# A change to a kernel

A Trainium2 kernel in Tile. Each change is traced through the code before it is run; then its result is given, and at the end why.

## The inputs

From the reference program:

~~~python
kernel_name = 'mk_flamingo_gated_d1_seqx_r4_f1fa02'
~~~

The reference program's inputs, by name, type and shape:

~~~text
x: float32 [4, 512, 512]
ctx_2048: float32 [4, 512, 512]
g_xattn: float32 [1]
g_ffn: float32 [1]
L0_xattn_ln_w: float32 [512]
L0_xattn_ln_b: float32 [512]
L0_xattn_wq: float32 [2048, 512]
L0_xattn_wq_scale: float32 []
L0_xattn_q_in_scale: float32 [512]
L0_xattn_wqx: float32 [2048, 512]
L0_xattn_wqx_scale: float32 []
L0_xattn_qx_in_scale: float32 [512]
L0_xattn_wk: float32 [1024, 512]
L0_xattn_wk_scale: float32 []
L0_xattn_k_in_scale: float32 [512]
L0_xattn_wv: float32 [1024, 512]
L0_xattn_wv_scale: float32 []
L0_xattn_v_in_scale: float32 [512]
L0_xattn_w_kv_x: float32 [2048, 512]
L0_xattn_qln_w: float32 [128]
L0_xattn_qln_b: float32 [128]
L0_xattn_kln_w: float32 [128]
L0_xattn_kln_b: float32 [128]
L0_xattn_qxln_w: float32 [128]
L0_xattn_qxln_b: float32 [128]
L0_xattn_kxln_w: float32 [128]
L0_xattn_kxln_b: float32 [128]
L0_xattn_wproj: float32 [512, 4096]
L0_xattn_proj_w_scale: float32 []
L0_xattn_proj_in_scale: float32 []
L0_xattn_proj_smooth: float32 [4096]
L0_ffn_w_gate_up: float32 [4096, 512]
L0_ffn_w_down: float32 [512, 2048]
~~~

## The kernel

This version passes the check below. Parts that the changes do not touch are left out, as marked.

~~~python
from contextlib import ExitStack
from functools import partial
import concourse.bass as bass
import concourse.tile as tile
from concourse import mybir
from concourse.masks import make_identity
from concourse._compat import with_exitstack
F32 = mybir.dt.float32
F16 = mybir.dt.float16
BF16 = mybir.dt.bfloat16
U16 = mybir.dt.uint16
AF = mybir.ActivationFunctionType
ALU = mybir.AluOpType
AX = mybir.AxisListType
PSUM = bass.MemoryType.PSUM
DRAM = bass.MemoryType.DRAM
B, S, H = 4, 512, 512
G, HPG, D = 8, 2, 128
NIC = H // 128
NT = S // 128
NCH = 2 * G * HPG
F = 2048
EPS = 1e-5
MAGIC = 1.5 * 2.0**23
ROUND7 = 1.5 * 2.0**30
FP8_TOP = 448.0 / 256.0
# ... lines 27 to 53 stand in the diff
    "td": [2, 2, 2, 0],
# ... lines 55 to 63 stand in the diff
    def __init__(self, tc, engine):
        self.tc, self.engine = tc, engine
    def __getattr__(self, name):
        f = getattr(self.engine, name)
        def call(*args, **kw):
            ins = f(*args, **kw)
            if self.on[0]:
                self.tc.keep_in_program_order(ins)
            return ins
        return call
@with_exitstack
def flamingo_kernel(
# ... lines 76 to 84 left out
    wall: bass.AP,
    qk_wb: bass.AP,
    smooth: bass.AP,
    wproj: bass.AP,
    wgu: bass.AP,
    wdn: bass.AP,
    out: bass.AP,
# ... lines 92 to 104 stand in the diff
    v.memset(ones, 1.0)
    ident16 = const.tile([128, 128], F16, name="ident16")
    v.tensor_copy(ident16, ident)
    mhalf = const.tile([128, 2, 3], F32, name="mhalf")
    v.memset(mhalf, -0.5)
    mhalf4 = const.tile([128, NT], F32, name="mhalf4")
    v.memset(mhalf4, -0.5)
    warm = const.tile([128, 1], F32, name="warm")
    sc.activation(warm, mhalf4[:, 0:1], AF.Exp)
    pp_p = ctx.enter_context(tc.tile_pool(name="pp_p", bufs=1, space=PSUM))
    keep = ctx.enter_context(ExitStack())
    xap = keep.enter_context(tc.tile_pool(name="xap", bufs=4))
    ptp = keep.enter_context(tc.tile_pool(name="ptp", bufs=3))
    attn = ctx.enter_context(ExitStack())
    pp_o = keep.enter_context(tc.tile_pool(name="pp_o", bufs=1, space=PSUM))
    zp = attn.enter_context(tc.tile_pool(name="zp", bufs=2))
    wfp = attn.enter_context(tc.tile_pool(name="wfp", bufs=4))
    def load_x(b):
        zs = []
        for tt in range(NT):
            xt = zp.tile([128, H], F32, name="xt", tag="xt", bufs=4)
            sy.dma_start(out=xt, in_=x[b * S + tt * 128 : b * S + tt * 128 + 128])
            zs.append(xt)
        return zs
    icol = const.tile([128, 4, NIC], F32, name="icol")
    sc.dma_start(out=icol, in_=in_cols)
    x_tiles = {0: load_x(0)}
    scl = const.tile([128, 8], F32, name="scl")
    sc.dma_start(out=scl[:, 0:6], in_=scales.broadcast_to((128, 6)))
    lnwb = const.tile([128, 2, NIC], F32, name="lnwb")
    sc.dma_start(out=lnwb, in_=ln_wb)
    def load_w(ty, g, ic, queue):
        wf = wfp.tile([128, 512], F32, name="wf")
        queue.dma_start(out=wf, in_=wall[ty, g, :, ic])
        return wf
# ... lines 140 to 145 stand in the diff
    sy.dma_start(out=smo, in_=smooth)
    tg = const.tile([128, 2], F32, name="tg")
    gk, hk, ck = [const.tile([128, 2, 128], F32, name=n) for n in ("gk", "hk", "ck")]
    cb = const.tile([128, 2], F32, name="cb")
    wmax = const.tile([128, 4], F32, name="wmax")
    rwmax = const.tile([128, 4], F32, name="rwmax")
    rs = const.tile([128, 4, NIC], F32, name="rs")
    lnq = const.tile([128, 2, 4, NIC], F32, name="lnq")
    sw = const.tile([128, 2, NIC, 3], F32, name="sw")
    swv = const.tile([128, 2, NIC], F32, name="swv")
    cs = const.tile([128, 4], F32, name="cs")
    rcs = const.tile([128, 4], F32, name="rcs")
    epsv = const.tile([128, 2, 2, 3], F32, name="epsv")
    rsm = const.tile([128, NCH], F32, name="rsm")
# ... lines 160 to 163 left out
    def consts_first():
        m4 = const.tile([128, 4], F32, name="m4")
        v.tensor_reduce(m4, icol, AX.X, ALU.max)
        mt = pp_o.tile([128, S], F32, name="mt", tag="po", bufs=1)
        pe.transpose(mt[0:4, 0:128], m4, ident)
        v.reciprocal(rs, icol)
        yield
        mx = const.tile([4, 1], F32, name="mx4")
        v.tensor_reduce(mx, mt[0:4, 0:128], AX.X, ALU.max)
        v.tensor_scalar(rs, rs, 2.0**-8, None, ALU.mult)
        dg = const.tile([4, 4], F32, name="dg")
        v.tensor_scalar(dg, ident[0:4, 0:4], mx, None, ALU.mult)
        pe.matmul(mt[:, 128:132], ones[0:4, :], dg, start=True, stop=True)
        yield
        v.tensor_copy(wmax, mt[:, 128:132])
        yield
        v.reciprocal(rwmax, wmax)
        yield
        for dst, t in (
            (sw[:, 0, :, 0], 0),
            (sw[:, 0, :, 1], 0),
            (sw[:, 0, :, 2], 1),
            (swv[:, 0], 2),
        ):
            v.tensor_scalar(dst, icol[:, t], rwmax[:, t : t + 1], None, ALU.mult)
    def consts_ln():
        for i in range(2):
# ... lines 191 to 208 stand in the diff
        rt = pp_o.tile([128, S], F32, name="rt", tag="po", bufs=1)
# ... lines 210 to 222 stand in the diff
        gp.tensor_tensor(hk, qb, kb, ALU.mult)
        v.tensor_reduce(cb, hk, AX.X, ALU.add)
        gp.tensor_tensor(hk, qw, kb, ALU.mult)
        h0 = const.tile([128, 2, 1], F32, name="h0")
        gp.tensor_copy(h0, hk[:, :, 0:1])
        gp.tensor_tensor(hk, hk, h0.broadcast_to((128, 2, 128)), ALU.subtract)
    def consts_gates():
        sc.activation(tg, gt, AF.Tanh)
        v.tensor_scalar(psc, psc, tg[:, 0:1], 256.0, ALU.mult, ALU.mult)
    wsum = const.tile([128, 48], F32, name="wsum")
    with attn as ph:
        wqp = ph.enter_context(tc.tile_pool(name="wqp", bufs=4))
        qkp = ph.enter_context(tc.tile_pool(name="qkp", bufs=3))
        n_blocks = [0]
        vp = ph.enter_context(tc.tile_pool(name="vp", bufs=1))
        v_tiles = [vp.tile([128, NT, 132], F32, name=f"vv{i}") for i in range(4)]
        for t in v_tiles:
            gp.memset(t[:, :, 128:130], 1.0)
        nk = ph.enter_context(tc.tile_pool(name="nk", bufs=1))
        z_tiles = [nk.tile([128, 3, 2, 128], F32, name=f"z{i}") for i in range(2)]
        for t in z_tiles:
            gp.memset(t[:, 0:2, :, 0:1], 1.0)
# ... lines 245 to 251 stand in the diff
        xa = {}
        wts = {}
# ... lines 254 to 357 stand in the diff
                    sy.dma_start(out=c, in_=ctxT[b, ic * 128 : ic * 128 + 128])
                    cf.append(c)
                return t_, cf
            for b in range(B):
# ... lines 362 to 414 stand in the diff
                self.qk = qkp.tile([128, NT // 2, 7, 2, 128], F16, name="qk")
                self.v = v_tiles[n_blocks[0] % 4]
                n_blocks[0] += 1
        class Pair:
            def __init__(self, k):
# ... lines 420 to 426 stand in the diff
                    self.ps = [pp_p.tile([128, 512], F32, name="ps_p", tag=f"pp{i}") for i in range(2)]
# ... lines 428 to 442 stand in the diff
                                pe.matmul(
# ... lines 444 to 451 stand in the diff
                    jk = zp.tile([128, 128], F32, name="jk", tag="jk", bufs=2)
                    sc.activation(
                        jk,
                        self.ps[i][:, s * 128 : s * 128 + 128],
                        AF.Square,
                        accum_out=self.ss[:, i, 0, s : s + 1],
                    )
            def var(self, i):
                ss = self.ss[:, i]
                v.scalar_tensor_tensor(
                    ss[:, 1], ss[:, 0], 1.0 / 128, epsv[:, self.ty, 0], ALU.mult, ALU.add
                )
                gp.tensor_tensor(ss[:, 2], ss[:, 1], mhalf[:, 0], ALU.pow)
            def vals(self, i):
                sc.copy(self.v[:, self.pr * 2 + i, 0:128], self.ps[i][:, 384:512])
            def out(self, i):
                ty, ps, z, r = self.ty, self.ps[i], self.z[:, :, i], self.ss[:, i, 2]
                for s in range(2):
                    sc.activation(
                        z[:, s, 1:128], ps[:, s * 128 + 1 : s * 128 + 128], AF.Copy, scale=r[:, s : s + 1]
                    )
                y, j = [zp.tile([128, 128], F32, name=n, tag=n, bufs=2) for n in ("y", "yj")]
                k = ps[:, 256:384]
                v.scalar_tensor_tensor(y, k, r[:, 2:3], gk[:, ty], ALU.mult, ALU.mult)
                v.scalar_tensor_tensor(
                    j, k, r[:, 2:3], ck[:, ty], ALU.mult, ALU.mult, accum_out=self.acc[:, i]
                )
                v.scalar_tensor_tensor(z[:, 2], y, y[:, 0:1], hk[:, ty], ALU.subtract, ALU.add)
            def split(self, low=None):
                z, hl = self.z, hl_tiles[self.k % 2]
                gp.tensor_tensor(
                    z[:, 2, :, 0:1], self.acc, cb[:, self.ty : self.ty + 1].broadcast_to((128, 2, 1)), ALU.add
                )
                sc.copy(hl[:, 0:3], z)
                gp.tensor_copy(hl[:, 6, :, 1:128], z[:, 2, :, 1:128])
                (low or gp).tensor_tensor(hl[:, 3:6], z, hl[:, 0:3], ALU.subtract)
            def turn(self):
                hl = hl_tiles[self.k % 2]
                so.dma_start_transpose(
                    self.qk[:, self.pr].rearrange("p c i q -> p (c i) q"),
                    hl.rearrange("p c i d -> p (c i d)"),
                )
        class Unit:
            def __init__(self, blk, j):
                self.blk, self.j = blk, j
                self.pt = ptp.tile([128, 2, NT, 256], F32, name="pt")
                self.ob = cp.tile([128, NT, 128], BF16, name="ob", bufs=3)
                self.ps, self.po = {}, {}
            def scores(self, h):
                qk, j = self.blk.qk, self.j
                ps = self.ps[h] = pp_s.tile([128, NT, 256], F32, name="ps_s")
                for t in range(NT):
                    for n, (kc, qc) in enumerate(((2, j), (5, j))):
                        pe.matmul(
# ... lines 506 to 510 left out
                            skip_group_check=True,
# ... lines 512 to 525 left out
            def shift(self, h):
                self.nm = sm.tile([128, 2], F16, name="nm", bufs=4)
                v.tensor_reduce(self.nm, self.mt, AX.X, ALU.max, negate=True)
# ... lines 529 to 532 left out
            def shift_mm(self, h):
                qk, ps = self.blk.qk, self.ps[h]
                for t in range(NT):
                    pe.matmul(
# ... lines 537 to 541 left out
                        skip_group_check=True,
# ... lines 543 to 545 left out
            def pv(self, h):
                vv, pt = self.blk.v, self.pt
                po = self.po[h] = pp_o.tile([128, 2, 132], F32, name="po", tag="po", bufs=1)
                for i in range(2):
                    for t in range(NT):
                        pe.matmul(
# ... lines 552 to 556 left out
                            skip_group_check=True,
                        )
            def evac(self, h):
                blk, po = self.blk, self.po.pop(h)
# ... lines 561 to 580 left out
            def turn_out(self):
                self.ot = cp.tile([128, NT, 128], F16, name="ot", bufs=2)
                so.dma_start_transpose(self.ot, self.oh.rearrange("p t d -> p (t d)"))
            def store(self):
                blk = self.blk
                c = blk.ty * 16 + blk.g * 2 + self.j
                sc.dma_start(out=cat_d[blk.b][:, :, c].rearrange("t d q -> d t q"), in_=self.ot)
        def weights(groups):
            todo = [(ty, g, ic) for ty, g in groups for ic in range(NIC)]
            got = []
            def load():
                if todo:
                    got.append(load_w(*todo.pop(0), sc))
            load()
            yield
# ... lines 596 to 608 stand in the diff
            for i in range(49):
                if wt is not None:
                    sc.activation(wt, wt, AF.Abs, accum_out=wsum[:, i - 1 : i])
                if i < 48:
                    src = (wgu if i < 32 else wdn).rearrange("p a b -> p (a b)")
                    wt = zp.tile([128, 512], F32, name="wt", tag="xt", bufs=4)
                    sc.dma_start(out=wt, in_=src[:, i % 32 * 512 : i % 32 * 512 + 512])
                yield
        def run(gen):
            if gen is not None:
                for _ in gen:
                    pass
        order = [(0, int(cfg["ord"][i]), int(cfg["ord"][i + 1])) for i in range(0, len(cfg["ord"]), 2)]
# ... lines 622 to 624 left out
        def pair_block(k):
            m = k // 2
            if m not in blocks:
                blocks[m] = Block(*order[m])
            return blocks[m]
        n_steps = 2 * len(order)
        groups = [(ty, g) for ty in range(2) for g in range(G)]
        n_self = 2 * G * B
        def go(gen, n=1):
            for _ in range(n):
                next(gen, None)
        plan = {}
        def put(gen, point, n=1):
            plan.setdefault(point, []).append((gen, n))
        LEAD = 9
        def background(point):
            for gen, n in plan.pop(point, ()):
                go(gen, n)
        units = {}
        turned = []
        split = []
        tiles = [[], [], []]
        def together(a, b):
            a, b = iter(a), iter(b)
            live = True
            while live:
                live = next(a, 0) is None
                live = (next(b, 0) is None) or live
        def half(n):
            return (units[n // 2], n % 2) if 0 <= n < 2 * n_steps else (None, 0)
# ... lines 655 to 661 stand in the diff
                background(5 * s + 2 * h + LEAD)
                w1, w2, w3 = [x.pop(0) if x else None for x in tiles]
                if u0:
                    u0.scores(h0)
                    u0.top(h0)
                if w2:
                    w2[0].out(w2[1])
                    tiles[2].append(w2)
                if w1:
                    w1[0].sq(w1[1])
                if u2:
                    u2.pv(h2)
                if u0:
                    u0.top_turn()
                    u0.shift(h0)
                    u0.shift_put(h0)
                if split:
                    split.pop().turn()
                if w1:
                    w1[0].vals(w1[1])
                if u1:
                    u1.shift_mm(h1)
                    u1.exps(h1)
                if w1:
# ... lines 686 to 693 stand in the diff
                if h == 0 and u3:
                    run(u3.quant())
                    u3.turn_out()
                    turned.append(units.pop((n - 3) // 2))
                    if len(turned) > 1:
# ... lines 699 to 778 stand in the diff
        for b in range(B):
            s = 5 * (n_self - 10 + 3 * b)
            put(c, s - 1)
            for i in cfg["cp"]:
                put(c, s + i)
        w = abs_sums()
        for s in range(n_self + 4, n_steps):
            put(w, 5 * s + 3)
        consts_gates()
        wp = [None] * 3
        cats, early = {}, {}
        def load_cat(i):
            if i in (0, 1):
                pool, tag = wqp, "wq"
            else:
                pool, tag = (ptp, "pt") if (i - 2) % 4 else (xap, "xa")
            cats[i] = pool.tile([128, NCH, 128], F16, name="cat", tag=tag)
            sy.dma_start(out=cats[i], in_=cat_d[i // NT][i % NT])
        def proj2_mm(ps, t, chunks=range(NCH)):
            for c in chunks:
# ... lines 799 to 813 stand in the diff
                wp[i] = xap.tile([128, 12, H], F16, name="wp", tag="xa")
                n = min(12, NCH - 12 * i)
                gp.dma_start(out=wp[i][:, 0:n], in_=wproj[:, 12 * i : 12 * i + n])
            if to_go == 9:
# ... lines 818 to 820 left out
            if to_go == 4:
                load_cat(2)
                early.update({i: pp_p.tile([128, 512], F32, name="ps_p", tag=f"pp{i}") for i in range(2)})
            for i, chunks in cfg["early"].get(str(to_go), ()):
                proj2_mm(early[i], i, range(*chunks))
        for point in sorted(plan):
# ... lines 827 to 830 left out
        Ordered.on[0] = False
    with ExitStack() as ph:
        ffp = ph.enter_context(tc.tile_pool(name="ffp", bufs=1, side="right"))
        x1p = ph.enter_context(tc.tile_pool(name="x1p", bufs=2, side="right"))
        sm = ph.enter_context(tc.tile_pool(name="sm2", bufs=4, side="right"))
        stg = ph.enter_context(ExitStack())
        wtp = stg.enter_context(tc.tile_pool(name="wtp", bufs=cfg["wb"], side="right"))
        pj = ph.enter_context(tc.tile_pool(name="pj", bufs=2, space=PSUM, side="right"))
# ... lines 839 to 916 left out
        Ordered.on[0] = bool(cfg["o2"])
        k = 0
        for _ in range(cfg["wb"]):
            load_wt()
        tiles, terns = [], []
# ... lines 922 to 941 left out
        Ordered.on[0] = False
# ... lines 943 to 997 left out
_OUTS = [((B * S, H), "float32")]
# ... lines 999 to 1005 left out
    wall = np.stack(
        [
            np.concatenate([rows(w) for w in ws], axis=3)
            for ws in (
                (p["wq"].reshape(G, HPG * D, H), p["wk"].reshape(G, D, H), p["wv"].reshape(G, D, H)),
                (p["wqx"].reshape(G, HPG * D, H), kvx[0], kvx[1]),
# ... lines 1012 to 1033 left out
def kernel(**inputs):
# ... lines 1035 to 1041 left out
    for i, a in enumerate(_layout(inputs)):
        a = _np.ascontiguousarray(a)
        arrays[f"in_{i}_dram"] = a
        args.append(nc.dram_tensor(f"in_{i}_dram", a.shape, _mybir.dt.from_np(a.dtype), kind="ExternalInput").ap())
    for i, (shape, dtype) in enumerate(_OUTS):
        dt = _mybir.dt.from_np(_np.dtype(dtype))
        args.append(nc.dram_tensor(f"out_{i}_dram", shape, dt, kind="ExternalOutput").ap())
# ... lines 1049 to 1051 left out
    got = tuple(r.results[0][f"out_{i}_dram"] for i in range(len(_OUTS)))
    return got[0].reshape(B, S, H)
~~~

## The check

Each version is built for the chip and then run in the instruction-level simulator with its race detector on. The run must end, and the outputs must be finite and agree with the reference within bounds. A version can fail by a data race, a semaphore race, a deadlock, NaN or inf, wrong values, a read of memory that it has not written, or a refusal by the build. The simulator fills memory that was never written with NaN and refuses most reads of bytes that still belong to an earlier tile. Tile gives a tile its slot at its first write; tiles of one tag take their slots in the order in which the code first writes them, while other ready work may be reordered; a deadlock over slots is found when the kernel is built.

## Change 1, to the kernel above

~~~diff
--- before.py
+++ after.py
@@ -27,27 +27,8 @@
 NUDGE = 1.0 + 2.0**-14
 KVX_SCALE = 2.0**8
 PLAN = {
-    "a": [-100, -100, -100, -100, -100, -100, -100, -100, -100, -100, -100, -100, -100, -100, -100, -100,
-        -100, -100, -100, -100, -100, -100, -100, -100],
-    "w1": [-100, -100, -100, -100, -100, -100, -100, -99, -99, -99, -99, -99, -95, -95, -87, -86],
-    "a1": [-99, -98, -97, -96, -96, -96, -96, -88, -87, -86, -85, -85, -85, -85, -85, -85, -84, -84, -84,
-        0, 1, 1, 2, 2, 2, 2, 2, 2, 3, 3, 5, 5, 5, 6, 7, 7, 7, 7, 8, 8],
-    "w2": [-4, 0, 1, 2, 3, 6, 11, 11, 11, 15, 16, 16, 16, 17, 18, 20],
-    "a2": [7, 7, 10, 13, 14, 14, 14, 15, 16, 17, 18, 20, 24, 26, 30, 30, 31, 31, 31, 33, 33, 34, 37, 41,
-        41, 43, 43, 45, 45, 45, 47, 47, 53, 53, 53, 53, 54, 55, 57, 61],
-    "a3": [55, 55, 55, 55, 55, 58, 58, 58, 60, 60, 60, 61, 63, 70, 70, 70, 70, 70, 70, 71, 73, 75, 75,
-        75, 75, 75, 78, 80, 81, 84, 84, 84, 84, 84, 84, 87, 88, 92, 92, 93],
-    "w3": [21, 22, 23, 23, 23, 25, 26, 31, 33, 43],
-    "anch": ["P0", "Q0", "P1", "H0", "R", "V0", "H1", "O0", "Q1", "-", "V1", "S0", "O1", "-", "S1", "P2"],
     "ord": "00101101202131300222120333321323",
-    "dv": [2, 4, 6, 7, 9, 20, 21, 22, 23, 24, 25, 26, 27, 28, 30, 32, 35, 36, 37, 38, 41, 44, 47],
-    "nv": [0, 1, 2, 3],
     "l3": "---pvppv",
-    "m1": "s",
-    "m2": "v",
-    "l1": "p",
-    "l2": "p",
-    "p0": 19,
     "early": {"4": [[0, [0, 16]]], "3": [[0, [16, 32]]], "2": [[1, [0, 16]]], "1": [[1, [16, 32]]]},
     "tn": 2,
     "tt": [0, 1, 1, 1, 1, 1, 1, 2, 1, 2, 1, 2, 2, 1, 1, 0],
@@ -55,9 +36,11 @@
     "wb": 3,
     "rev": 0,
     "o2": 1,
-    "vl": 3,
     "cp": [4, 5, 9, 10],
-    "cl": "pppp",
+    "extra": [2],
+    "bs": "svsv",
+    "ws": "sss",
+    "bg": [1.5, 2.1],
 }
 class Ordered:
     on = [False]
@@ -92,13 +75,13 @@
 ):
     nc = tc.nc
     cfg = PLAN
-    v, sc, pe, so = [Ordered(tc, e) for e in (nc.vector, nc.scalar, nc.tensor, nc.sync)]
-    gp, sy = nc.gpsimd, nc.sync
+    v, sc, pe, gp, so = [Ordered(tc, e) for e in (nc.vector, nc.scalar, nc.tensor, nc.gpsimd, nc.sync)]
+    sy = nc.sync
     const = ctx.enter_context(tc.tile_pool(name="const", bufs=1))
     dram = ctx.enter_context(tc.tile_pool(name="dram", bufs=1, space=DRAM))
     cat_d = [dram.tile([NT, 128, NCH, 128], F16, name=f"cat_d{b}") for b in range(B)]
     rsm_d = dram.tile([NCH, 128], F32, name="rsm_d")
-    qx_d = [dram.tile([128, NIC, S], F16, name=f"qx_d{b}") for b in range(B)]
+    qx_d = [dram.tile([128, NIC, S], BF16, name=f"qx_d{b}") for b in range(B)]
     ident = const.tile([128, 128], F32, name="ident")
     make_identity(nc, ident)
     ones = const.tile([128, 128], F32, name="ones")
@@ -140,6 +123,9 @@
     wf0 = [load_w(0, 0, ic, sc) for ic in range(NIC)]
     wb = ptp.tile([128, 2, 2, 384], F32, name="wb", tag="pt")
     sy.dma_start(out=wb, in_=qk_wb.broadcast_to((128, 2, 2, 384)))
+    wt1 = ptp.tile([128, NIC, 512], F32, name="wt1", tag="pt")
+    for ic in range(NIC):
+        sy.dma_start(out=wt1[:, ic], in_=wall[0, 1, :, ic])
     gt = const.tile([128, 2], F32, name="gt")
     sy.dma_start(out=gt, in_=gates.broadcast_to((128, 2)))
     smo = const.tile([128, NCH], F32, name="smo")
@@ -191,18 +177,22 @@
             v.tensor_tensor(
                 lnq[:, i], rs, lnwb[:, i : i + 1].broadcast_to((128, 4, NIC)), ALU.mult
             )
-    def consts_rest(load_rsr):
+    def consts_eps():
         for dst, t in ((sw[:, 1, :, 0], 3), (sw[:, 1, :, 1], 3)):
             v.tensor_scalar(dst, icol[:, t], rwmax[:, t : t + 1], None, ALU.mult)
         v.tensor_tensor(cs, wmax, scl[:, 0:4], ALU.mult)
-        v.reciprocal(rsm, smo)
         v.tensor_scalar(cs, cs, 256.0, None, ALU.mult)
         v.tensor_tensor(psc, scl[:, 4:5], scl[:, 5:6], ALU.mult)
         v.reciprocal(rcs, cs)
+        v.tensor_tensor(rcs, rcs, rcs, ALU.mult)
+        for ty, s, t in ((0, 0, 0), (0, 1, 0), (0, 2, 1), (1, 0, 3), (1, 1, 3)):
+            for i in range(2):
+                v.tensor_scalar(epsv[:, ty, i, s : s + 1], rcs[:, t : t + 1], EPS, None, ALU.mult)
+    def consts_out(load_rsr):
+        v.reciprocal(rsm, smo)
         v.tensor_scalar(
             rsm[:, 0:16], rsm[:, 0:16], cs[:, 2:3], 2.0**-8, ALU.mult, ALU.mult
         )
-        v.tensor_tensor(rcs, rcs, rcs, ALU.mult)
         v.tensor_scalar(
             rsm[:, 16:32], rsm[:, 16:32], 2.0**-8 / KVX_SCALE, None, ALU.mult
         )
@@ -210,13 +200,11 @@
         pe.transpose(rt[0:NCH, 0:128], rsm, ident)
         rr = const.tile([NCH, 128], F32, name="rr")
         v.tensor_copy(rr, rt[0:NCH, 0:128])
-        sy.dma_start(out=rsm_d, in_=rr)
+        so.dma_start(out=rsm_d, in_=rr)
         for i in range(2):
             load_rsr(i)
-        for ty, s, t in ((0, 0, 0), (0, 1, 0), (0, 2, 1), (1, 0, 3), (1, 1, 3)):
-            for i in range(2):
-                v.tensor_scalar(epsv[:, ty, i, s : s + 1], rcs[:, t : t + 1], EPS, None, ALU.mult)
     def consts_keys():
+        sc.activation(wb[:, :, :, 0:128], wb[:, :, :, 0:128], AF.Copy, scale=D**-0.5)
         qw, qb, kw, kb = [wb[:, i, :, a : a + 128] for a in (0, 256) for i in range(2)]
         gp.tensor_tensor(gk, qw, kw, ALU.mult)
         gp.tensor_tensor(ck, qb, kw, ALU.mult)
@@ -245,7 +233,6 @@
         hl_tiles = [nk.tile([128, 7, 2, 128], F16, name=f"hl{i}") for i in range(2)]
         for t in hl_tiles:
             gp.memset(t[:, 6, :, 0:1], 1.0)
-        ep = ph.enter_context(tc.tile_pool(name="ep", bufs=4))
         cp = ph.enter_context(tc.tile_pool(name="cp", bufs=2))
         sm = ph.enter_context(tc.tile_pool(name="sm", bufs=4))
         pp_s = ph.enter_context(tc.tile_pool(name="pp_s", bufs=2, space=PSUM))
@@ -254,104 +241,92 @@
         rsr = {}
         def load_rsr(i):
             rsr[i] = cp.tile([128, 8, 128], F32, name="rsr", bufs=2)
-            sy.dma_start(
+            so.dma_start(
                 out=rsr[i].rearrange("p c d -> p (c d)"),
                 in_=rsm_d[8 * i : 8 * i + 8].rearrange("c (o d) -> o (c d)", o=1).broadcast_to((128, 1024)),
             )
-        def prep_self(b):
-            t_ = xa[0, b] = xap.tile([128, NIC, 3, S], F16, name="xa")
-            zs = x_tiles.pop(b, None) or load_x(b)
-            yield
-            mv = sm.tile([128, NT, 2], F32, name="mv1")
-            for tt in range(NT):
+        class Batch:
+            def __init__(self, b):
+                self.b = b
+                self.xa = xa[0, b] = xap.tile([128, NIC, 3, S], F16, name="xa")
+                self.zs = x_tiles.pop(b, None) or load_x(b)
+                self.mv = sm.tile([128, NT, 2], F32, name="mv1")
+                self.t2 = sm.tile([128, 3, NT], F32, name="t21")
+                self.yb = {}
+            def stats(self, tt):
                 st = sm.tile([128, 6], F32, name="st1")
-                v.bn_stats(st, zs[tt])
-                if tt:
-                    v.bn_aggr(mv[:, tt - 1], st_)
-                st_ = st
-                yield
-            v.bn_aggr(mv[:, NT - 1], st_)
-            yield
-            t2 = sm.tile([128, 3, NT], F32, name="t21")
-            v.tensor_scalar(t2[:, 0], mv[:, :, 1], 1.0 + EPS, EPS * EPS, ALU.mult, ALU.add)
-            gp.tensor_tensor(t2[:, 1], t2[:, 0], mhalf4, ALU.pow)
-            yield
-            v.scalar_tensor_tensor(t2[:, 2], mv[:, :, 0], -1.0, t2[:, 1], ALU.mult, ALU.mult)
-            yield
-            for tt in range(NT):
-                r, m = t2[:, 1, tt : tt + 1], t2[:, 2, tt : tt + 1]
-                if tt % 2 if b == 0 else tt in cfg["nv"]:
-                    v.tensor_scalar(zs[tt], zs[tt], r, m, ALU.mult, ALU.add)
+                v.bn_stats(st, self.zs[tt])
+                v.bn_aggr(self.mv[:, tt], st)
+            def factor(self):
+                t2 = self.t2
+                v.tensor_scalar(t2[:, 0], self.mv[:, :, 1], 1.0 + EPS, EPS * EPS, ALU.mult, ALU.add)
+                gp.tensor_tensor(t2[:, 1], t2[:, 0], mhalf4, ALU.pow)
+            def mean(self):
+                v.scalar_tensor_tensor(self.t2[:, 2], self.mv[:, :, 0], -1.0, self.t2[:, 1], ALU.mult, ALU.mult)
+            def norm(self, tt, on):
+                z, r, m = self.zs[tt], self.t2[:, 1, tt : tt + 1], self.t2[:, 2, tt : tt + 1]
+                if on == "v":
+                    v.tensor_scalar(z, z, r, m, ALU.mult, ALU.add)
                 else:
-                    sc.activation(zs[tt], zs[tt], AF.Identity, scale=r, bias=m)
-                if b:
-                    yield
-            if b == 0:
-                yield
-            pss, ybs, yhs = {}, {}, {}
-            def turn_x(ic):
-                if b == 0 and ic > 1:
-                    ps = pp_s.tile([128, 2, S], F32, name="ps_s")[:, 0]
-                else:
-                    ps = pp_o.tile(
-                        [128, S], F32, name="ps_t", tag="po" if b == 0 and ic else "rb", bufs=1
-                    )
+                    sc.activation(z, z, AF.Identity, scale=r, bias=m)
+            def turn(self, ic, ps=None):
+                if ps is None:
+                    ps = pp_o.tile([128, S], F32, name="ps_t", tag="rb", bufs=1)
                 for tt in range(NT):
                     pe.transpose(
                         ps[:, tt * 128 : tt * 128 + 128],
-                        zs[tt][:, ic * 128 : ic * 128 + 128],
+                        self.zs[tt][:, ic * 128 : ic * 128 + 128],
                         ident,
                     )
-                pss[ic] = ps
-            def scale(ic, ts=range(4)):
-                if ts[0]:
-                    yb = ybs[ic]
-                elif b == 0 and ic == 2:
-                    yb = ep.tile([128, 4, S], BF16, name="yb", tag="e", bufs=1)
-                else:
-                    yb = zp.tile([128, 4, S], BF16, name="yb", tag="yb", bufs=2)
-                for t in ts:
+                self.ps = ps
+            def scale(self, ic, on, ts=range(4)):
+                if ic not in self.yb:
+                    self.yb[ic] = zp.tile([128, 4, S], BF16, name="yb", tag="yb", bufs=3)
+                yb = self.yb[ic]
+                for t, e in zip(ts, on):
                     w, o = lnq[:, 0, t, ic : ic + 1], lnq[:, 1, t, ic : ic + 1]
-                    if ic == 1 if b == 0 else (ic * 4 + t + 16 * (b - 1)) in cfg["dv"]:
-                        v.tensor_scalar(yb[:, t], pss[ic], w, o, ALU.mult, ALU.add)
+                    if e == "v":
+                        v.tensor_scalar(yb[:, t], self.ps, w, o, ALU.mult, ALU.add)
                     else:
-                        sc.activation(yb[:, t], pss[ic], AF.Identity, scale=w, bias=o)
-                ybs[ic] = yb
-            def clip(ic):
-                v.tensor_scalar(ybs[ic], ybs[ic], -FP8_TOP, FP8_TOP, ALU.max, ALU.min)
-            def nudge(ic):
-                yh = yhs[ic] = ybs[ic].bitcast(F16)
-                v.tensor_scalar(yh, ybs[ic], NUDGE, None, ALU.mult)
-            def fp8(ic):
-                yh = yhs[ic]
-                yx = zp.tile([128, S], F16, name="yx", tag="yx", bufs=2)
-                v.tensor_scalar(
-                    t_[:, ic].bitcast(U16), yh[:, 0:3].bitcast(U16), ROUND7, ROUND7, ALU.add, ALU.subtract
-                )
-                v.tensor_scalar(
-                    yx.bitcast(U16), yh[:, 3].bitcast(U16), ROUND7, ROUND7, ALU.add, ALU.subtract
-                )
-                sy.dma_start(out=qx_d[b][:, ic], in_=yx)
-            todo = [(turn_x, ic) for ic in range(NIC)] if b == 0 else [(turn_x, 0)]
-            none = lambda ic: None
-            for ic in range(NIC + 1 if b else 0):
-                early, late = [partial(scale, ts=ts) if ic < NIC else none for ts in ((0, 1), (2, 3))]
-                turn = turn_x if ic + 1 < NIC else none
-                todo += [(early, ic), (clip, ic - 1), (late, ic), (nudge, ic - 1), (turn, ic + 1), (fp8, ic - 1)]
-            if b:
-                todo = [(f, ic) for f, ic in todo if ic >= 0 and f is not none]
-            if b == 0:
-                todo = todo[:4] + [(scale, 0), (scale, 1), (scale, 2)] + [
-                    (f, ic) for ic in range(NIC) for f in (clip, nudge, fp8)
-                ]
-                todo.insert(10, (scale, 3))
-            for f, ic in todo:
-                f(ic)
-                yield
+                        sc.activation(yb[:, t], self.ps, AF.Identity, scale=w, bias=o)
+            def fp8(self, ic, part=None):
+                y = self.yb[ic][:, 0:3]
+                if part in (None, 0):
+                    so.dma_start(out=qx_d[self.b][:, ic], in_=self.yb[ic][:, 3])
+                    v.tensor_scalar(y, y, -FP8_TOP, FP8_TOP, ALU.max, ALU.min)
+                if part in (None, 1):
+                    v.tensor_scalar(y.bitcast(F16), y, NUDGE, None, ALU.mult)
+                if part in (None, 2):
+                    v.tensor_scalar(
+                        self.xa[:, ic].bitcast(U16), y.bitcast(U16), ROUND7, ROUND7, ALU.add, ALU.subtract
+                    )
+            def pieces(self, on):
+                for tt in range(NT):
+                    self.stats(tt)
+                    yield 0.7, 0
+                self.factor()
+                yield 0.1, 0
+                self.mean()
+                for tt in range(NT):
+                    self.norm(tt, "s")
+                    yield 0.05, 0.6
+                for ic in range(NIC + 1):
+                    if ic:
+                        self.fp8(ic - 1, 0)
+                        yield 0.6, 0
+                        self.fp8(ic - 1, 1)
+                        yield 0.6, 0
+                        self.fp8(ic - 1, 2)
+                        yield 0.5, 0
+                    if ic < NIC:
+                        yield "PE"
+                        self.turn(ic)
+                        self.scale(ic, on)
+                        yield 0.58 * on.count("v"), 0.58 * on.count("s")
         def prep_cross():
             def load(b):
                 t_ = xa[1, b] = xap.tile([128, NIC, 3, S], F16, name="xa")
-                sy.dma_start(out=t_[:, :, 0], in_=qx_d[b])
+                sy.dma_start(out=t_[:, :, 0].bitcast(BF16), in_=qx_d[b])
                 cf = []
                 for ic in range(NIC):
                     c = zp.tile([128, S], F32, name="cf", tag="xt", bufs=4)
@@ -362,53 +337,59 @@
                 t_, cf = load(b)
                 yield
                 for ic in range(NIC):
+                    y = t_[:, ic, 0]
+                    v.tensor_scalar(y.bitcast(BF16), y.bitcast(BF16), -FP8_TOP, FP8_TOP, ALU.max, ALU.min)
+                    v.tensor_scalar(y, y.bitcast(BF16), NUDGE, None, ALU.mult)
+                    v.tensor_scalar(y.bitcast(U16), y.bitcast(U16), ROUND7, ROUND7, ALU.add, ALU.subtract)
                     sc.copy(t_[:, ic, 1], cf[ic])
-                    (gp if cfg["cl"][ic] == "p" else v).tensor_tensor(t_[:, ic, 2], cf[ic], t_[:, ic, 1], ALU.subtract)
+                    gp.tensor_tensor(t_[:, ic, 2], cf[ic], t_[:, ic, 1], ALU.subtract)
                     yield
-        def prep_w(ty, g, wf, mul="v", low="v"):
-            wq = wts[ty, g] = wqp.tile([128, NIC, 2, 512], F16, name="wq")
-            ms = sm.tile([128, NIC, 3], F32, name="ms", bufs=2)
-            def mean(ic):
-                if mul == "s":
-                    for s in range(3):
-                        jk = zp.tile([128, 128], F32, name="jk", tag="jk", bufs=2)
-                        sc.activation(
-                            jk, wf[ic][:, s * 128 : s * 128 + 128], AF.Copy, accum_out=ms[:, ic, s : s + 1]
-                        )
-                    return
+        class Weights:
+            def __init__(self, ty, g, wf):
+                self.ty, self.wf = ty, wf
+                self.wq = wts[ty, g] = wqp.tile([128, NIC, 2, 512], F16, name="wq")
+                self.ms = sm.tile([128, NIC, 3], F32, name="ms", bufs=2)
+            def mean(self, ic):
+                ms = self.ms[:, ic]
                 v.tensor_reduce(
-                    ms[:, ic],
-                    wf[ic][:, 0:384].rearrange("p (s d) -> p s d", d=128),
-                    AX.X,
-                    ALU.add,
-                    negate=True,
+                    ms, self.wf[ic][:, 0:384].rearrange("p (s d) -> p s d", d=128), AX.X, ALU.add, negate=True
                 )
-            def shift(ic):
-                v.scalar_tensor_tensor(
-                    ms[:, ic], ms[:, ic], (-1.0 if mul == "s" else 1.0) / 128, sw[:, ty, ic], ALU.mult, ALU.mult
+            def shift(self, ic):
+                ms = self.ms[:, ic]
+                v.scalar_tensor_tensor(ms, ms, 1.0 / 128, sw[:, self.ty, ic], ALU.mult, ALU.mult)
+            def vals(self, ic):
+                w = self.wf[ic][:, 384:512]
+                sc.activation(w, w, AF.Copy, scale=swv[:, self.ty, ic : ic + 1])
+            def scale(self, ic, on):
+                for s, e in enumerate(on):
+                    w = self.wf[ic][:, s * 128 : s * 128 + 128]
+                    a, m = sw[:, self.ty, ic, s : s + 1], self.ms[:, ic, s : s + 1]
+                    if e == "v":
+                        v.tensor_scalar(w, w, a, m, ALU.mult, ALU.add)
+                    else:
+                        sc.activation(w, w, AF.Identity, scale=a, bias=m)
+            def high(self, ic):
+                sc.copy(self.wq[:, ic, 0], self.wf[ic])
+            def low(self, ic, on="v"):
+                (gp if on == "p" else v).tensor_tensor(
+                    self.wq[:, ic, 1], self.wf[ic], self.wq[:, ic, 0], ALU.subtract
                 )
-            def scale(ic):
-                w = wf[ic][:, 384:512]
-                sc.activation(w, w, AF.Copy, scale=swv[:, ty, ic : ic + 1])
-                for s in range(3):
-                    w = wf[ic][:, s * 128 : s * 128 + 128]
-                    a, m = sw[:, ty, ic, s : s + 1], ms[:, ic, s : s + 1]
-                    if mul == "s":
-                        sc.activation(w, w, AF.Identity, scale=a, bias=m)
-                    else:
-                        v.tensor_scalar(w, w, a, m, ALU.mult, ALU.add)
-            def split(ic):
-                sc.copy(wq[:, ic, 0], wf[ic])
-                (gp if low == "p" else v).tensor_tensor(
-                    wq[:, ic, 1], wf[ic], wq[:, ic, 0], ALU.subtract
-                )
-            steps = [(f, ic) for ic in range(NIC) for f in (mean, shift, scale, split)]
-            if mul == "s":
-                steps = [(f, ic) for f in (mean, shift) for ic in range(NIC)]
-                steps += [(f, ic) for ic in range(NIC) for f in (scale, split)]
-            for f, ic in steps:
-                f(ic)
-                yield
+            def pieces(self, on, then=None):
+                for ic in range(NIC + 1):
+                    if ic < NIC:
+                        self.mean(ic)
+                        self.shift(ic)
+                        yield 0.8, 0
+                    if ic:
+                        self.low(ic - 1)
+                        if then:
+                            then(ic - 1)
+                        yield 0.7, 0
+                    if ic < NIC:
+                        self.vals(ic)
+                        self.scale(ic, on)
+                        self.high(ic)
+                        yield 0.27 * on.count("v"), 0.82 + 0.3 * on.count("s")
         class Block:
             def __init__(self, ty, g, b):
                 self.ty, self.g, self.b = ty, g, b
@@ -420,7 +401,7 @@
                 blk = pair_block(k)
                 self.ty, self.g, self.b, self.qk, self.v = blk.ty, blk.g, blk.b, blk.qk, blk.v
                 self.k, self.pr = k, k % 2
-                if k == 1:
+                if k in (1, 2):
                     ps = pp_s.tile([128, 2, 512], F32, name="ps_s")
                     self.ps = [ps[:, 0], ps[:, 1]]
                 else:
@@ -428,15 +409,17 @@
                 self.ss = sm.tile([128, 2, 3, 3], F32, name="ss")
                 self.acc = sm.tile([128, 2, 1], F32, name="acc")
                 self.z = z_tiles[k % 2]
-            def mm(self, tiles):
+            def mm(self, tiles, ics=range(NIC), between=None):
                 xt, wq = xa[self.ty, self.b], wts[self.ty, self.g]
                 if self.ty == 0:
                     parts = [(0, 256, 0), (256, 384, 1), (384, 512, 2)]
                     parts = [(a, z, ((t, 0), (t, 1))) for a, z, t in parts]
                 else:
                     parts = [(0, 256, ((0, 0), (0, 1))), (256, 512, ((1, 0), (1, 1), (2, 0)))]
-                for a, z, terms in parts:
-                    for ic in range(NIC):
+                for n, (a, z, terms) in enumerate(parts):
+                    if between and n == 1:
+                        between()
+                    for ic in ics:
                         for i in tiles:
                             tk = slice((self.pr * 2 + i) * 128, (self.pr * 2 + i + 1) * 128)
                             for t, h in terms:
@@ -444,8 +427,9 @@
                                     self.ps[i][:, a:z],
                                     xt[:, ic, t, tk],
                                     wq[:, ic, h, a:z],
-                                    start=(ic == 0 and (t, h) == terms[0]),
+                                    start=(ic == 0 and n == 0 and (t, h) == terms[0]),
                                     stop=(ic == NIC - 1 and (t, h) == terms[-1]),
+                                    skip_group_check=True,
                                 )
             def sq(self, i):
                 for s in range(3):
@@ -596,13 +580,17 @@
             load()
             yield
             for ty, g in groups:
-                n = 0
-                for _ in prep_w(ty, g, got, "v", cfg["l3"][g] if ty == 0 else "v"):
-                    n += 1
-                    if n % 4 == 0:
-                        load()
-                    if n % 4 in (3, 0):
-                        yield
+                w = Weights(ty, g, got)
+                for ic in range(NIC):
+                    w.mean(ic)
+                    w.shift(ic)
+                    w.vals(ic)
+                    w.scale(ic, "vvv")
+                    yield
+                    w.high(ic)
+                    w.low(ic, cfg["l3"][g] if ty == 0 else "v")
+                    load()
+                    yield
                 del got[:NIC]
         def abs_sums():
             wt = None
@@ -655,7 +643,9 @@
         def step(s, k):
             if 0 <= s < n_steps:
                 units[s] = Unit(blocks[s // 2], s % 2)
-            q = Pair(k) if k < n_steps else None
+            if k is not None and k < n_steps:
+                need(k)
+            q = Pair(k) if k is not None and k < n_steps else None
             for h in range(2):
                 n = 2 * s + h
                 (u0, h0), (u1, h1), (u2, h2), (u3, _) = [half(n - i if s >= 0 else -1) for i in range(4)]
@@ -686,8 +676,10 @@
                     w1[0].var(w1[1])
                     tiles[1].append(w1)
                 if q:
-                    q.mm((h,))
+                    q.mm((h,), between=at_hook)
                     tiles[0].append((q, h))
+                else:
+                    at_hook()
                 if w3 and w3[1]:
                     w3[0].split()
                     split.append(w3[0])
@@ -699,80 +691,143 @@
                         turned.pop(0).store()
                 if u2:
                     run(u2.evac(h2))
+                beside()
                 background(5 * s + 1 + 2 * h + LEAD)
             background(5 * s + 4 + LEAD)
+        wf2, wf3 = [], []
+        def late(b):
+            batch = Batch(b)
+            yield 0, 9
+            yield from batch.pieces(cfg["bs"])
+        def weights_2():
+            w = Weights(0, 2, wf2)
+            yield from w.pieces(cfg["ws"], lambda ic: wf3.append(load_w(0, 3, ic, so)))
+        def weights_3():
+            w = Weights(0, 3, wf3)
+            yield from w.pieces(cfg["ws"])
+        behind = []
+        def advance(item):
+            item[2] = next(item[1], None)
+            if item[2] is None:
+                behind.remove(item)
+            return item[2]
+        def at_hook():
+            for item in behind:
+                if item[2] == "PE":
+                    advance(item)
+                    return
+        def beside(dve=cfg["bg"][0], act=cfg["bg"][1]):
+            while dve > 0 and act > 0:
+                item = next((x for x in behind if x[2] != "PE"), None)
+                if item is None:
+                    return
+                got = advance(item)
+                if isinstance(got, tuple):
+                    dve, act = dve - got[0], act - got[1]
+        def need(k):
+            blk = pair_block(k)
+            for item in list(behind):
+                if item[0] in ((blk.ty, blk.g), blk.b):
+                    while advance(item) is not None:
+                        pass
         Ordered.on[0] = True
-        a, w, c = prep_self(0), prep_w(0, 0, wf0, "v", "p"), consts_first()
-        go(a, 2)
-        go(c)
-        go(a)
-        go(c)
-        go(a)
-        go(c)
-        go(a)
-        go(c, 2)
-        go(a, 2)
+        b0, w0 = Batch(0), Weights(0, 0, wf0)
+        first = consts_first()
+        b0.stats(0)
+        go(first)
+        b0.stats(1)
+        go(first)
+        b0.stats(2)
+        go(first)
+        b0.stats(3)
+        go(first)
+        b0.factor()
+        go(first)
         consts_ln()
-        go(w)
-        go(a)
-        go(w)
-        go(a)
-        go(w)
-        go(a)
-        go(w, 2)
-        go(a)
-        go(w)
-        go(a, 2)
-        go(w)
-        go(a, 4)
-        go(w)
-        go(a)
-        run(w)
-        go(a, 2)
-        w1, w2 = [
-            prep_w(0, g, [load_w(0, g, ic, sy) for ic in range(NIC)], cfg[f"m{g}"], cfg[f"l{g}"])
-            for g in (1, 2)
+        consts_eps()
+        w0.mean(0)
+        w0.vals(0)
+        w0.vals(1)
+        w0.mean(1)
+        b0.mean()
+        for tt in range(NT):
+            b0.norm(tt, "svsv"[tt])
+        w0.shift(0)
+        w0.shift(1)
+        w0.scale(0, "vvv")
+        banks = []
+        for ic in range(NIC):
+            if ic == 2:
+                banks = pp_s.tile([128, 2, S], F32, name="ps_s")
+            ps = banks[:, ic - 2] if ic > 1 else pp_o.tile([128, S], F32, name="ps_t", tag=("rb", "po")[ic], bufs=1)
+            b0.turn(ic, ps)
+            b0.pss = getattr(b0, "pss", []) + [ps]
+        x_tiles[1] = load_x(1)
+        pairs = [Pair(0), Pair(1)]
+        def scale0(ic, on):
+            b0.ps = b0.pss[ic]
+            b0.scale(ic, on)
+        behind += [
+            [(0, 1), Weights(0, 1, [wt1[:, ic] for ic in range(NIC)]).pieces("sss"), 0],
+            [1, None, 0],
+            [(0, 2), weights_2(), 0],
+            [(0, 3), weights_3(), 0],
+            [2, late(2), 0],
+            [3, late(3), 0],
         ]
-        a1, a2, a3 = [prep_self(b) for b in range(1, B)]
-        pairs = {}
-        def part(name, i=None):
-            if name == "R":
-                consts_rest(load_rsr)
-                sc.activation(wb[:, :, :, 0:128], wb[:, :, :, 0:128], AF.Copy, scale=D**-0.5)
-                return consts_keys()
-            if name == "P":
-                pairs[i] = Pair(i)
-                pairs[i].mm((0, 1))
-                if i == 2:
-                    tiles[0].append((pairs[i], 1))
-                    tiles[1].append((pairs[i], 0))
-            if name == "Q" or (name == "P" and i == 2):
-                for t in range(1 if i == 2 else 2):
-                    pairs[i].sq(t)
-            if name == "H" or (name == "P" and i == 2):
-                for t in range(1 if i == 2 else 2):
-                    pairs[i].vals(t)
-            if name == "V" or (name == "P" and i == 2):
-                for t in range(1 if i == 2 else 2):
-                    pairs[i].var(t)
-            if name == "O":
-                for t in range(2):
-                    pairs[i].out(t)
-            if name == "S":
-                pairs[i].split(v)
-                pairs[i].turn()
-        streams = dict(a=a, w1=w1, a1=a1, w2=w2, a2=a2, a3=a3)
-        for k_, gen in streams.items():
-            for point in cfg[k_]:
-                put(gen, point)
-        background(-100)
-        for i, act in enumerate(cfg["anch"]):
-            part(act[0], int(act[1]) if act[1:] else None)
-            background(i - 99)
-        w, c = weights(groups[3:]), prep_cross()
-        for point in cfg["w3"]:
-            put(w, point)
-        for s in range(20, n_steps):
+        w1 = behind[0]
+        scale0(0, "ssss")
+        w0.high(0)
+        w0.low(0)
+        wf2.append(load_w(0, 2, 0, so))
+        w0.mean(2)
+        w0.shift(2)
+        b0.fp8(0)
+        for ic in range(NIC):
+            if ic:
+                w0.high(ic)
+                w0.low(ic)
+                wf2.append(load_w(0, 2, ic, so))
+                b0.fp8(ic)
+            for p in pairs:
+                p.mm((0, 1), (ic,))
+            if ic == 0:
+                w0.mean(3)
+                w0.shift(3)
+                w0.vals(2)
+                w0.vals(3)
+            if ic + 1 < NIC:
+                w0.scale(ic + 1, "vvv")
+                scale0(ic + 1, "svsv" if ic == 0 else "ssss")
+        b1 = Batch(1)
+        behind[1][1] = b1.pieces(cfg["bs"])
+        consts_keys()
+        p0, p1 = pairs
+        p0.sq(0)
+        p0.sq(1)
+        p0.var(0)
+        p0.var(1)
+        p1.sq(0)
+        advance(w1)
+        p1.sq(1)
+        p0.out(0)
+        p0.out(1)
+        p0.vals(0)
+        p0.vals(1)
+        p1.var(0)
+        p1.var(1)
+        p0.split(v)
+        p0.turn()
+        advance(w1)
+        p1.out(0)
+        p1.out(1)
+        p1.vals(0)
+        p1.vals(1)
+        p1.split(v)
+        p1.turn()
+        consts_out(load_rsr)
+        w, c = weights(groups[4:]), prep_cross()
+        for s in range(16, n_steps):
             put(w, 5 * s + 3)
         for s in range(n_steps - 46, n_steps - 22, 4):
             put(w, 5 * s + 1)
@@ -799,15 +854,16 @@
                 pe.matmul(
                     ps, cats[t][:, c], wp[c // 12][:, c % 12], start=(c == 0), stop=(c == NCH - 1)
                 )
-        for point in range(-5, LEAD):
-            background(point)
+        step(-1, 2)
+        step(-1, 3)
         for s in range(n_steps):
-            Ordered.on[0] = cfg["p0"] <= s < n_steps - 3
+            Ordered.on[0] = s < n_steps - 3
             if s in (36, 68):
                 load_rsr(s // 32 + 1)
-            if s in (0, 2):
-                step(-1, s + 3 + s // 2)
-            step(s, s + 4 if s < 2 else s + 5)
+            if s in cfg["extra"]:
+                step(-1, s + 4)
+            k = s + 4 + sum(s >= x for x in cfg["extra"])
+            step(s, k)
             to_go = n_steps - s
             if to_go in (16, 12, 8):
                 i = 4 - to_go // 4
~~~

### Trace

1. The diff, in order.
 - PLAN drops the point lists and adds `extra`, `bs`, `ws`, `bg`.
 - `gp` becomes Ordered; `sy` stays the raw sync engine.
 - `qx_d` becomes BF16.
 - `wt1` takes a `pt` slot.
 - `consts_rest` is split into `consts_eps` and `consts_out`; the `wb` scaling moves into `consts_keys`.
 - `ep` is removed and tag `yb` goes to 3 buffers.
 - `prep_self` becomes `Batch` (tags `xa`, `xt`, `yb`, `rb`).
 - `prep_cross` rounds the query part itself.
 - `prep_w` becomes `Weights`.
 - Pairs 1 and 2 use `ps_s`.
 - `mm` gains `ics`, `between` and one start per bank.
 - `step` calls `need`, `at_hook` and `beside` over the list `behind`.
 - The startup is written out by hand, and the step indices change.

2. Start flags. `start=(ic == 0 and n == 0 and (t, h) == terms[0])` fires once per `ps[i]`, which is [128,512] F32, 2 KiB, one bank. The Trainium skill (PSUM) says that this first matmul clears the written bits of the bank, and that a later one without the flag overwrites where the bit is clear and adds where it is set. For ic=0, columns 0:256 start; 256:384 and 384:512 find clear bits and overwrite. For ic=1 to 3 every part adds. Tiles 0 and 1 lie in different banks. Interleaving by `ic` is correct.

3. PSUM slots. Does Pair 2 in `ps_s` block the scores? The first takers of `ps_s` (2 buffers of two banks) are `banks`, Pair 1, Pair 2, then the scores of unit 0. `banks` is read last by `scale0(3)`, before Pair 2 exists. Pair 2's `sq`, `vals` and `out` finish inside `step(-1, 3)`, before step 0. Banks: pp_p 2, pp_o 2 (`po`, `rb`), pp_s 4, in all 8. This closes.

4. Step indices. s=0 gives k=4 and s=1 gives k=5; s=2 runs `step(-1, 6)` and then k=7; s=3 gives k=8, and afterwards k=s+5. Every pair 0 to 7 is made once. The scores of step 2 need pairs 2 and 3, both made before step 0. Fine.

5. `qx_d` in BF16. `so.dma_start` sends `yb[:, 3]` before the clip, and the clip covers only 0:3. `prep_cross` reads it back through `.bitcast(BF16)`, clips, multiplies into F16 in place at equal element size, and rounds. These are the old operations, done later. Values keep their meaning.

6. The `wf` chain. `then(ic-1)` loads wf3 after `low(ic-1)` has been written, so each of the four `wf` buffers is released by an instruction already ahead. The same holds for wf2 after `w0.low(ic)`. No cycle there.

7. `xt` buffers. `zs` of one batch are four tiles of tag `xt`, bufs=4, so one batch holds every slot until its `turn(3)`, because each `turn(ic)` reads all four `zs[tt]`. `x_tiles[1]` is loaded after the four turns of b0: fine. Can a later batch be read in `behind` before the earlier one has done `turn(3)`? `beside` picks `next((x for x in behind if x[2] != "PE"), None)`, so a batch parked at "PE" is skipped and the next item runs. This is followed with budgets dve 1.5, act 2.1.

8. First calls. `need(2)` flushes (0,1). Then:
 - step(-1,2): h0 gives b1 stats 0 to 2 (dve −0.6); h1 gives stats 3, factor and four norms (act −0.3).
 - step(-1,3): h0 parks b1 at "PE", then w2 does mean 0, scale 0, mean 1. In h1 the hook runs b1 turn(0), then three fp8 pieces (dve −0.2).
 - Step 0: `need(4)` is block 2 = (0,1,1), which flushes b1 entirely. Each half then advances w2 by low, scale, mean.

 b2 was never touched before b1 ended, so that pair is safe.

9. Middle calls.
 - s=1 h0: w2 ends (dve about 0.1 left) and w3 does mean 0. h1: scale 0, mean 1, low 0.
 - `step(-1, 6)`: its two halves take w3 through low 2.
 - s=2 h0: w3 ends; `late(2)` makes Batch(2), whose four loads take the `xt` slots, and yields (0, 9). h1: b2 stats 0 to 2.
 - s=3 h0: b2 stats 3, factor, norms 0 to 3, act −0.3. h1: b2 yields "PE"; dve is still 1.5, so `late(3)` runs, makes Batch(3), queues four `xt` loads, and yields (0, 9).
 - s=4 h0: `at_hook` runs b2 `turn(0)` and `scale(0)`; `beside` does fp8 parts 0.6+0.6+0.5 and stops at −0.2. h1: the hook finds no "PE"; `beside` moves b2 to "PE", which is not a tuple and costs nothing, then takes b3: `stats(0)`, `stats(1)`, `stats(2)`.

 A small rounding difference around zero in the w2 or w3 calls shifts this by a piece or so. It does not alter the pattern: each ic of b2 before the last spends 1.7 of dve, parks at "PE" on the following call, and gives that call to b3.

10. Does `need` rescue it? b2 first appears in `ord` at block 8 (`02`), pairs 16 and 17. k=16 comes at s=11. At s=4, k=9 belongs to block 4 (g2, b0), so b2 is not flushed.

11. Consequence. b3's `v.bn_stats(st, self.zs[0])` waits for its load; the load's first write waits for an `xt` slot held by b2. That slot is released only after b2's `turn(3)`. `turn(3)` writes a `ps_t` of tag `rb`, bufs=1, which needs b2's `scale(2)` to have read the previous one. With `bs` = "svsv", two of its four operations are `v.tensor_scalar`. `v` is Ordered and on for s < n_steps−3, and these operations are traced after the b3 `bn_stats`. So `bn_stats` waits for the load, the load for `turn(3)`, `turn(3)` for the DVE part of `scale(2)`, and that for `bn_stats`. The unordered `sy` queue does not help: the load lacks a slot, not a queue position. The old code ran separate point lists `a2`, `a3`, with a3 starting at 55 after a2's later turns.

12. Remaining places. `consts_eps` writes `rcs` squared before `epsv` and before any `var`. `rsm` needs `cs`, written earlier in `consts_eps`. `wt1` is written by its four loads before w1 reads it. `behind[1][1]` is filled before any `beside`. Nothing here fails earlier.

13. Forecast: the ordering cycle of step 11 is fixed by the traced order and does not depend on timing. Slot waits are resolved at build, so the expected first failure is a deadlock over the `xt` slots between batches 2 and 3.

Verdict before the run: it deadlocks (chance of passing: 7 in 100).

### Result

The version deadlocked.

~~~text
DeadlockException: Deadlock detected!
Tile xt_1636 (needed by I-1637, InstDMACopy from kernel.py::109) is waiting for a slot of tag 'xt' (without tag= or offset=, a tile's tag is its name) of pool 'zp' (bufs=4); all of that tag's slots are held by xt_1362, xt_1364, xt_1366, xt_1368.
If the tiles on a line above must be live at the same time, raise bufs= for their tag or give some of them another tag.
  line 1105, in kernel: with _tile.TileContext(nc) as tc:
~~~

## Trying a fix

Step 11 found it: the load for xt_1636 is batch 3's, and xt_1362, xt_1364, xt_1366 and xt_1368 are batch 2's four tiles. `beside` must hold a batch back until the earlier one leaves `behind`. Separately, `range(16, n_steps)` writes group 4's `wq` before pair 23 frees group 0's.

~~~diff
--- before.py
+++ after.py
@@ -719,5 +719,8 @@
         def beside(dve=cfg["bg"][0], act=cfg["bg"][1]):
             while dve > 0 and act > 0:
-                item = next((x for x in behind if x[2] != "PE"), None)
+                first_b = next((x[0] for x in behind if isinstance(x[0], int)), None)
+                item = next(
+                    (x for x in behind if x[2] != "PE" and (isinstance(x[0], tuple) or x[0] == first_b)), None
+                )
                 if item is None:
                     return
@@ -828,5 +831,5 @@
         consts_out(load_rsr)
         w, c = weights(groups[4:]), prep_cross()
-        for s in range(16, n_steps):
+        for s in range(18, n_steps):
             put(w, 5 * s + 3)
         for s in range(n_steps - 46, n_steps - 22, 4):
~~~

Batch 3 now loads only after batch 2's last turn, and `need` still completes it before pair 22. Group 4's first `high` moves from the end of step 17 to the end of step 19, after pair 23's matmuls, matching the kernel's earlier timing. The remaining risk is the ordered `gp` queue: its `wp` loads wait for `xa` slots, and the late block order is left out. Chance of passing: 77 in 100.

The patched version passed the check.

The run confirms the patched version for the check; it was not run on a chip. Holding batch 3 until batch 2 leaves `behind` cures the reported cycle. It gives up letting batch 3 fill batch 2's parked halves, which four `xt` slots could not hold in this order. The second hunk removes another cycle, by the printed code: group 4's first `high` is an ordered `sc.copy` at the end of step 17. It waits for pair 23's matmuls in step 18, and these wait for pair 22's ordered `sc` reads of the same PSUM tiles, some of them traced behind that copy. A start at 17 would put the copy at the end of step 18, behind those reads. No run reports this second cycle or tests the hunk alone. The forecast's `wp` doubt rests on left-out order.

## Why change 1 failed

The rule that decides is that an instruction kept in program order must not need a slot whose release depends on instructions traced behind it on the same engine. Batch 3's first `v.bn_stats` breaks it. The rule comes from `Ordered`, `bufs=4` of tag `xt` and the tool's slot rule.

Before the change, batch 2's last turn was traced at point 43, and `a3` made its loads only from point 55.

On a chip. The build stops while the instructions are being ordered, so no program exists and nothing reaches a chip.

The trace in hindsight. Step 11 decided it, on the calls of steps 8 and 9 and the check of `need` in step 10, and these hold. The same `rb` wait already binds at `turn(2)`, through the "v" operations of `scale(1)`. The message names tiles and no batch; that they belong to batches 2 and 3 rests on the traced calls. The failing run bears out the forecast over `xt`, and the patched version no longer meets it. The trace did not examine the start of the `weights(groups[4:])` points and so missed the `wq` cycle, which follows from the printed code and which the failing run did not report.

To carry over. When a background scheduler may skip a parked item, check whether an item run in its place needs slots that the parked one still holds, and whether an ordered instruction that waits for such a slot is traced ahead of work on its engine that must run to free it.
